# A change to a kernel

A Trainium2 kernel in Tile. Each change is traced through the code before it is run; then its result is given, and at the end why.

## The inputs

The reference program's inputs, by name, type and shape:

~~~text
x: float32 [1, 2048, 256]
ctx_2048: float32 [1, 1601, 512]
mask_S_fk1: float32 [2048]
mask_S_fk0: float32 [2048]
L0_xattn_Wq: float32 [256, 1024]
L0_xattn_Wk: float32 [512, 1024]
L0_xattn_Wv: float32 [512, 1024]
L0_xattn_Wo: float32 [1024, 256]
L0_xattn_bo: float32 [256]
L0_xattn_token_indices_A: int32 [2]
L0_xattn_token_indices_B: int32 [2]
L1_xattn_wq: float32 [256, 256]
L1_xattn_wk: float32 [512, 64]
L1_xattn_wv: float32 [512, 64]
L1_xattn_wo: float32 [256, 256]
L1_xattn_norm_w: float32 [256]
L2_xattn_Wq: float32 [256, 1024]
L2_xattn_Wk: float32 [512, 1024]
L2_xattn_Wv: float32 [512, 1024]
L2_xattn_Wo: float32 [1024, 256]
L2_xattn_bo: float32 [256]
L2_xattn_token_indices_A: int32 [2]
L2_xattn_token_indices_B: int32 [2]
L3_xattn_Wq: float32 [256, 1024]
L3_xattn_Wk: float32 [512, 1024]
L3_xattn_Wv: float32 [512, 1024]
L3_xattn_Wo: float32 [1024, 256]
L3_xattn_bo: float32 [256]
L3_xattn_token_indices_A: int32 [2]
L3_xattn_token_indices_B: int32 [2]
~~~

## The kernel

This version passes the check below. Parts that the changes do not touch are left out, as marked.

~~~python
from collections import deque, namedtuple
from contextlib import ExitStack
import concourse.bass as bass
import concourse.tile as tile
from concourse import mybir
from concourse.bass import ts
from concourse.masks import make_identity
from concourse._compat import with_exitstack
FP = mybir.dt.float32
BF = mybir.dt.bfloat16
I32 = mybir.dt.int32
AF = mybir.ActivationFunctionType
ALU = mybir.AluOpType
AX = mybir.AxisListType
PSUM = bass.MemoryType.PSUM
P = 128
QB = 512
SUPPRESS = 20.0
EPS = 1e-5
Piece = namedtuple("Piece", "run cost")
def spans(total, step):
    return [(a, min(step, total - a)) for a in range(0, total, step)]
@with_exitstack
def tile_cross_attention_stack(ctx: ExitStack, tc: tile.TileContext, t: dict, out: bass.AP):
    nc = tc.nc
    x, cond = t["x"], t["ctx_2048"]
    _, S, C = x.shape
    _, T, CT = cond.shape
    NQ = S // P
    NC = C // P
    NCT = CT // P
    NB = S // QB
    QT = QB // P
    TCH = spans(T, P)
    NT = len(TCH)
    TBK = spans(T, 512)
# ... lines 37 to 43 stand in the diff
    probs = ctx.enter_context(tc.tile_pool(name="probs", bufs=NP))
    work = ctx.enter_context(tc.tile_pool(name="work", bufs=2))
    small = ctx.enter_context(tc.tile_pool(name="small", bufs=2))
    dram = ctx.enter_context(tc.tile_pool(name="dram", bufs=1, space=bass.MemoryType.DRAM))
    ps_o = ctx.enter_context(tc.tile_pool(name="ps_o", bufs=1, space=PSUM))
    ps_m = ctx.enter_context(tc.tile_pool(name="ps_m", bufs=1, space=PSUM))
    scores_pools = ctx.enter_context(ExitStack())
    ident = const.tile([P, P], FP, name="ident")
    make_identity(nc, ident)
    ones = const.tile([P, P], FP, name="ones")
    nc.vector.memset(ones, 1.0)
    class Scores:
        turn = 0
        def by_pairs(self):
            scores_pools.close()
            self.pairs = scores_pools.enter_context(tc.tile_pool(name="ps_s", bufs=2, space=PSUM))
            self.third = scores_pools.enter_context(tc.tile_pool(name="ps_b", bufs=1, space=PSUM))
            self.banks = None
        def singly(self):
            scores_pools.close()
            self.pairs = self.third = None
            self.banks = scores_pools.enter_context(tc.tile_pool(name="ps_t", bufs=6, space=PSUM))
        def pair(self, shape=(2, QB)):
            return self.pairs.tile([P, *shape], FP, name="s")
        def b(self):
            return self.third.tile([P, 2, QB], FP, name="b")
        def heads(self, three):
            if self.banks:
                return [self.banks.tile([P, 1, QB], FP, name="t") for _ in range(2)]
            self.turn += 1
            return [self.b() if three and self.turn % 3 == 0 else self.pair()]
    psum = Scores()
    psum.by_pairs()
    xs = const.tile([P, NB, NC, QB], FP, name="xs")
# ... lines 78 to 85 left out
    NTOK = 4 * NL
# ... lines 87 to 101 left out
    def key_order(tok):
        N = NT + NTAIL
# ... lines 104 to 117 left out
        before = probs.tile(square, FP, name="p")
# ... lines 119 to 123 left out
        pair = probs.tile(square, FP, name="p")
        first = const.tile([P, NTOK], FP, name="first")
# ... lines 126 to 139 left out
        nc.vector.tensor_tensor(where, tok, rank, ALU.subtract)
        nc.vector.tensor_tensor(where, where, first, ALU.mult)
        nc.vector.tensor_scalar(keep, first, -4.0 * T, 4.0 * T, ALU.mult, ALU.add)
        nc.vector.tensor_tensor(where, where, keep, ALU.add)
        mine = small.tile([P, NTOK], FP, name="mine", bufs=1)
        nc.vector.tensor_tensor(mine, tok, first, ALU.mult)
        wide = [P, N, NTOK]
        def tokens_of(v):
            return v.rearrange("p (o j) -> p o j", o=1).to_broadcast(wide)
        def at_positions(v):
            return v.rearrange("p (n o) -> p n o", o=1).to_broadcast(wide)
        test = probs.tile(wide, FP, name="p")
        src = const.tile([P, N], FP, name="src")
        spec = probs.tile([P, N], FP, name="p")
        place = probs.tile([P, N], FP, name="p")
        nc.vector.tensor_tensor(test, at_positions(pos), tokens_of(where), ALU.is_ge)
        nc.vector.tensor_reduce(src, test, AX.X, ALU.add)
        nc.vector.tensor_tensor(src, src, pos, ALU.add)
        nc.vector.tensor_scalar(place, pos, count, float(T), ALU.add, ALU.subtract)
        nc.vector.scalar_tensor_tensor(src, place, 0.0, src, ALU.is_lt, ALU.mult)
        nc.vector.tensor_tensor(test, at_positions(place), tokens_of(rank), ALU.is_equal)
        nc.vector.tensor_tensor(test, test, tokens_of(mine), ALU.mult)
        nc.vector.tensor_reduce(spec, test, AX.X, ALU.add)
        nc.vector.tensor_tensor(src, src, spec, ALU.add)
# ... lines 164 to 176 stand in the diff
        for c in range(4 * i, min(4 * i + 4, NT)):
            a, n = TCH[c]
            rows = probs.tile([P, CT], FP, name="p")
            nc.gpsimd.indirect_dma_start(
                out=rows[:n, :], out_offset=None, in_=cond[0],
                in_offset=bass.IndirectOffsetOnAxis(ap=src_rows[:n, c : c + 1], axis=0),
            )
            pt = psum.pair((NCT, P))
            for k in range(NCT):
                nc.tensor.transpose(pt[:, k, :n], rows[:n, ts(k, P)], ident[:n, :n])
            for k, ct in zip(range(0, NCT, 2), tiles):
                to = ct[:, :, a - a0 : a - a0 + n]
                if k:
                    nc.vector.tensor_copy(to, pt[:, k : k + 2, :n])
                else:
# ... lines 192 to 198 stand in the diff
    bias_rows = const.tile([P, S], BF, name="bias_rows")
    def three_parts(src, shape, put):
        rest = src
        for i in range(2):
            part = small.tile([P, *shape], BF, name=f"part{i}")
            nc.vector.tensor_copy(part, rest)
            nc.vector.tensor_copy(put(i), part)
            less = small.tile([P, *shape], FP, name=f"less{i}")
            nc.vector.tensor_tensor(less, rest, part, ALU.subtract)
            rest = less
        nc.vector.tensor_copy(put(2), rest)
    def token_rows():
        masks = probs.tile([P, 2, NQ], FP, name="p")
        with nc.allow_non_contiguous_dma(reason="2048 values of a mask, once"):
            nc.sync.dma_start(out=masks[:, 0, :], in_=t["mask_S_fk1"].rearrange("(n p) -> p n", p=P))
            nc.sync.dma_start(out=masks[:, 1, :], in_=t["mask_S_fk0"].rearrange("(n p) -> p n", p=P))
        nc.vector.tensor_scalar(masks, masks, -1.0, 1.0, ALU.mult, ALU.add)
        nc.vector.tensor_scalar(masks, masks, -SUPPRESS, None, ALU.mult)
        bias_cols = probs.tile([P, QT, P], FP, name="p")
# ... lines 218 to 221 left out
        row_of = small.tile([P, 2], FP, name="row_of", bufs=1)
# ... lines 223 to 227 left out
        for b in range(NB):
# ... lines 229 to 233 left out
            pt = ps_m.tile([P, QT, P], FP, name="pm")
# ... lines 235 to 237 left out
        for l in range(NL):
            marks = probs.tile([P, 2, NTAIL], FP, name="p")
            for to, j in ((0, 0), (1, 2)):
# ... lines 241 to 244 left out
                nc.vector.scalar_tensor_tensor(
                    marks[:, to, :], src_tail, tok[:, 4 * l + j + 1 : 4 * l + j + 2],
                    marks[:, to, :], ALU.is_equal, ALU.max,
# ... lines 248 to 250 left out
            nc.vector.tensor_scalar(tail_keys[l], only, row_of[:, 0:1], None, ALU.mult)
            nc.vector.scalar_tensor_tensor(
                tail_keys[l], marks[:, 1, :], row_of[:, 1:2], tail_keys[l], ALU.mult, ALU.add
            )
    bo_of = []
    with nc.allow_non_contiguous_dma(reason="columns of 256 values"):
        for name in masked_names:
            bo_of.append(const.tile([P, NC], FP, name="bo_" + name))
            nc.gpsimd.dma_start(out=bo_of[-1], in_=t[name + "bo"].rearrange("(k p) -> p k", p=P))
    normw = const.tile([P, NC], FP, name="normw")
    with nc.allow_non_contiguous_dma(reason="one column of 256 values"):
        nc.gpsimd.dma_start(out=normw, in_=t["L1_xattn_norm_w"].rearrange("(k p) -> p k", p=P))
    QUARTERS = (0, 32, 64, 96)
    den_rows = const.tile([P, 4], FP, name="den_rows")
    one_row = const.tile([P, 1], FP, name="one_row")
    sel = const.tile([64, 4, 4, 32], FP, name="sel")
    nc.gpsimd.memset(sel, 0.0)
    for h, r in enumerate(QUARTERS):
        nc.gpsimd.tensor_copy(den_rows[:, h : h + 1], ident[:, r + 16 : r + 17])
        nc.gpsimd.tensor_copy(
# ... lines 271 to 277 stand in the diff
        BLOCKS, HEADS = 8, 2
        SUBS = [(0, 1)]
        def __init__(self, l):
            self.l, self.name = l, masked_names[l]
        def load(self, n):
            u = Block()
            u.layer, u.n = self, n
            u.kT = u.v = None
            u.wq = weights.tile([P, NC, P], FP, name="wq")
            u.wk = weights.tile([P, NCT, P], FP, name="wk", bufs=1)
            u.wv = weights.tile([P, NCT, P], FP, name="wv", bufs=1)
            for to, w in ((u.wq, "Wq"), (u.wk, "Wk"), (u.wv, "Wv")):
                nc.sync.dma_start(
                    out=to,
                    in_=t[self.name + w][:, ts(n, P)].rearrange("(k p) f -> p k f", p=P),
                )
            return u
        def load_wo(self, u):
            u.wo = weights.tile([P, C], FP, name="wo")
            nc.sync.dma_start(out=u.wo, in_=t[self.name + "Wo"][ts(u.n, P), :])
        def projections(self, u):
# ... lines 299 to 321 stand in the diff
        def own_values(self, u):
# ... lines 323 to 340 stand in the diff
        name = "L1_xattn_"
        ks = vs = None
        def load(self, n):
            u = Block()
            u.layer, u.n = self, n
            u.kT = u.v = None
            if n == 0:
                self.wk = weights.tile([P, NCT, 64], FP, name="wk", bufs=1)
                self.wv = weights.tile([P, NCT, 64], FP, name="wv", bufs=1)
                for to, w in ((self.wk, "wk"), (self.wv, "wv")):
                    nc.sync.dma_start(
                        out=to, in_=t[self.name + w].rearrange("(k p) f -> p k f", p=P)
                    )
            u.wq = weights.tile([P, NC, 4, 32], FP, name="wq")
            nc.gpsimd.memset(u.wq, 0.0)
            with nc.allow_non_contiguous_dma(reason="16 columns of a head at a time"):
                for k in range(NC):
                    nc.sync.dma_start(
                        out=u.wq[:, k, :, :16],
                        in_=t[self.name + "wq"][ts(k, P), ts(n, 64)].rearrange(
# ... lines 361 to 363 left out
            for k in range(NC):
                nc.gpsimd.tensor_scalar(
                    u.wq[:, k], u.wq[:, k], normw[:, k : k + 1], None, ALU.mult
                )
            return u
        def load_wo(self, u):
            u.wo = weights.tile([P, C], FP, name="wo")
            nc.gpsimd.memset(u.wo, 0.0)
            for h, r in enumerate(QUARTERS):
                nc.sync.dma_start(
                    out=u.wo[r : r + 16, :],
                    in_=t[self.name + "wo"][64 * u.n + 16 * h : 64 * u.n + 16 * h + 16, :],
                )
        def projections(self, u):
            if u.n:
                return None
# ... lines 380 to 402 stand in the diff
                if u.kT is None:
                    u.kT = heads.tile([P, T], FP, name="kT")
                pk = ps_m.tile([P, QB], FP, name="pm")[:, :n]
                nc.tensor.matmul(
                    pk, sel[:, u.n].rearrange("p h d -> p (h d)"), self.ks[:, a : a + n],
                    start=True, stop=True,
                )
                nc.scalar.activation(u.kT[:, a : a + n], pk, AF.Identity, bias=one_row)
            return [Piece(lambda a=a, n=n: spread(a, n), n / 512) for a, n in TBK]
        def own_values(self, u):
            def spread():
                u.v = heads.tile([P, NT, 32], FP, name="v")
                nc.gpsimd.memset(u.v, 0.0)
                nc.gpsimd.memset(u.v[:, :, 16:17], 1.0)
                for c0, n, m in ((0, NT - 1, P), (NT - 1, 1, TCH[-1][1])):
                    nc.gpsimd.tensor_copy(
                        u.v[:m, c0 : c0 + n, :16], self.vs[:m, c0 : c0 + n, ts(u.n, 16)]
                    )
# ... lines 421 to 439 stand in the diff
        for k in range(NC):
            for q in range(QT):
                nc.tensor.transpose(pt[:, k, ts(q, P)], x_rows[b][:, q, ts(k, P)], ident)
        nc.scalar.copy(xs[:, b, 0, :], pt[:, 0, :])
        nc.vector.tensor_copy(xs[:, b, 1, :], pt[:, 1, :])
    def keep(l, b):
        nc.sync.dma_start(out=xT_dram[l][b], in_=xs[:, b])
    def norm_factors(l, b):
        held = {}
        def squares():
            held["x"] = work.tile([P, NC, QB], FP, name="xT")
            nc.scalar.activation(held["x"], xs[:, b], AF.Square)
        def rms():
            pt = ps_m.tile([P, QT], FP, name="pm")
            for q in range(QT):
                for k in range(NC):
                    nc.tensor.matmul(
# ... lines 457 to 467 stand in the diff
        ]
    def rows_out(b):
        pt = psum.pair((QT, C))
        for q in range(QT):
            for k in range(NC):
                nc.tensor.transpose(pt[:, q, ts(k, P)], xs[:, b, k, ts(q, P)], ident)
        rows = work.tile([P, QT, C], FP, name="ct", bufs=3)
        half = QT // 2
        nc.scalar.copy(rows[:, :half, :], pt[:, :half, :])
        nc.vector.tensor_copy(rows[:, half:, :], pt[:, half:, :])
        for q0 in (0, half):
            nc.sync.dma_start(
                out=out[0, b * QB + q0 * P : b * QB + (q0 + half) * P, :].rearrange(
                    "(n p) c -> p n c", p=P
                ),
                in_=rows[:, q0 : q0 + half, :],
            )
    def columns(q):
        return slice(q, QB, QT)
    def on_all_partitions(cols, to):
        n = cols.shape[1]
        rows = dram.tile([4, P, QT], FP, name="cols", bufs=4)[:n]
        with nc.allow_non_contiguous_dma(reason="1024 values, four at a time"):
            nc.sync.dma_start(out=rows.rearrange("h p q -> p h q"), in_=cols)
        for tile_, heads_ in to:
            src = rows[heads_].rearrange("(o h) p q -> o (h p q)", o=1)
            nc.sync.dma_start(out=tile_, in_=src.to_broadcast(tile_.shape))
    class Unit:
        def __init__(self, l, u, b, sub):
            self.l, self.u, self.b, self.sub = l, u, b, sub
            self.layer = u.layer
            self.pair = self.layer.SUBS[sub]
            self.masked = isinstance(self.layer, Masked)
            self.p = [None] * NT
# ... lines 502 to 504 left out
        def transposed_x(self):
            if self.masked and self.u.n == 0:
                return xs[:, self.b]
            xt = work.tile([P, NC, QB], FP, name="xT")
            nc.sync.dma_start(out=xt, in_=xT_dram[self.l][self.b])
            return xt
        def masked_scores(self, c):
            a, m = TCH[c]
            s = psum.pair()
            for h in range(2):
                r = self.rows(h)
                nc.tensor.matmul(
                    s[:m, h, :], self.u.kT[r, a : a + m], self.q[r, :],
                    start=True, stop=(a != TAIL),
                )
            if a == TAIL:
                for h in range(2):
                    r = self.rows(h)
                    nc.tensor.matmul(
                        s[:m, h, :], tail_keys[self.layer.l][r, :], bias_rows[r, ts(self.b, QB)],
                        start=False, stop=True,
                    )
            p = self.p[c] = probs.tile([P, 2, QB], FP, name="p")
            nc.scalar.copy(p[:m], s[:m])
            if c == 1:
                self.top = work.tile([P, 2, QB], FP, name="top", bufs=1)
                nc.vector.tensor_tensor(self.top, s, self.p[0], ALU.max)
            elif c:
                nc.vector.tensor_tensor(self.top[:m], s[:m], self.top[:m], ALU.max)
        def row_maxima(self, i, h, s):
            full = QT * (NK - 1)
            r = self.rows(h)
            if i < full:
                q, k = divmod(i, NK - 1)
                todo = [(q, *TBK[k], 0)]
            else:
                todo = [(q, TAIL, NTAIL, q * NTAIL) for q in range(QT)]
            for q, a, n, at in todo:
                nc.tensor.matmul(
                    s[:, at : at + n], self.q[r, columns(q)], self.u.kT[r, a : a + n],
                    start=True, stop=True,
                )
                yield
        def row_maximum(self, i, h, s):
            if i == 0 and h == 2:
                self.top = small.tile([P, 4, QT, NK], FP, name="row_top")
            of = slice(h, h + s.shape[1])
            q, k = divmod(i, NK - 1)
            if q < QT:
                nc.vector.tensor_reduce(self.top[:, of, q, k : k + 1], s, AX.X, ALU.max)
            else:
                nc.vector.tensor_reduce(
                    self.top[:, of, :, NK - 1],
                    s[:, :, : QT * NTAIL].rearrange("p h (q k) -> p h q k", k=NTAIL),
                    AX.X, ALU.max,
                )
        def maxima(self):
            ntop = small.tile([P, len(self.pair), QT], FP, name="ntop")
            if self.masked:
                pt = psum.pair((2, QT, P))
                for h in range(2):
                    for q in range(QT):
                        nc.tensor.transpose(pt[:, h, q, :], self.top[:, h, columns(q)], ident)
                nc.vector.tensor_reduce(ntop, pt, AX.X, ALU.max, negate=True)
                self.spread = work.tile([P, 2, QB], FP, name="spread", bufs=1)
                on_all_partitions(
                    ntop, [(self.spread.rearrange("n h q -> n (h q)"), slice(0, 2))]
                )
            else:
                nc.vector.tensor_reduce(ntop, self.top, AX.X, ALU.max, negate=True)
                on_all_partitions(
                    ntop,
                    [(self.q[r + 16 : r + 17, :], slice(h, h + 1)) for h, r in enumerate(QUARTERS)],
                )
        def maxima_spread(self):
            self.less = psum.b()
            nc.scalar.copy(self.less, self.spread)
        def subtract(self, c):
            m = TCH[c][1]
            nc.vector.tensor_tensor(self.p[c][:m], self.p[c][:m], self.less[:m], ALU.add)
        def masked_exp(self, c):
            m = TCH[c][1]
            p = self.p[c]
            nc.scalar.activation(p[:m], p[:m], AF.Exp)
            if c == 0:
                self.sums = work.tile([P, 2, QB], FP, name="sums")
                nc.gpsimd.tensor_copy(self.sums, p)
            else:
                nc.gpsimd.tensor_tensor(self.sums[:m], self.sums[:m], p[:m], ALU.add)
        def scores_again(self, c, h, s):
            a, m = TCH[c]
            r = self.rows(h)
            nc.tensor.matmul(
                s[:m], self.u.kT[r, a : a + m], self.q[r, :], start=True, stop=True
            )
            yield
        def grouped_exp(self, c, h, s):
            m = TCH[c][1]
            if h % 2 == 0:
                p = probs.tile([P, 2, QB], FP, name="p")
                self.p[c] = (self.p[c] or ()) + (p,)
            of = slice(h % 2, h % 2 + s.shape[1])
            nc.scalar.activation(self.p[c][h // 2][:m, of, :], s[:m], AF.Exp)
        def values(self, c, part=None):
            u = self.u
            _, m = TCH[c]
            if c == 0 and not part:
                self.po = ps_o.tile([P, QB], FP, name="po")
            for h in range(len(self.pair)):
                r = self.rows(h)
                if self.masked:
                    to, v, p = self.po[r, :], u.v[:m, c, r], self.p[c][:m, h, :]
                else:
                    at = ts(part, QB // 2)
                    to, v = self.po[r, at], u.v[:m, c, :]
                    p = self.p[c][h // 2][:m, h % 2, at]
                nc.tensor.matmul(
                    to, v, p, start=(c == 0 and not part), stop=(c == NT - 1 and part != 0)
                )
            if c == NT - 1 and part != 0:
                self.oT = work.tile([P, QB], FP, name="oT", bufs=1)
                nc.scalar.copy(self.oT, self.po)
# ... lines 627 to 629 left out
        def denominators(self):
            rden = small.tile([P, len(self.pair), QT], FP, name="rden")
            if self.masked:
                h = 0
                for pt in psum.heads(False):
                    of = range(h, h + pt.shape[1])
                    pt = pt.rearrange("p h (q k) -> p h q k", k=P)
                    for h in of:
                        for q in range(QT):
                            nc.tensor.transpose(
                                pt[:, h - of[0], q, :], self.sums[:, h, columns(q)], ident
                            )
                    h += 1
                    nc.vector.tensor_reduce(rden[:, of[0] : h, :], pt, AX.X, ALU.add)
                nc.vector.reciprocal(rden, rden)
            else:
                pd = ps_m.tile([P, QT, 4], FP, name="pm")
                for q in range(QT):
                    nc.tensor.matmul(
                        pd[:, q, :], self.oT[:, columns(q)], den_rows, start=True, stop=True
                    )
                nc.vector.reciprocal(rden, pd.rearrange("p q h -> p h q"))
            self.by = work.tile([P, QB], FP, name="by", bufs=1)
            on_all_partitions(
                rden,
                [(self.by[self.rows(h)], slice(h, h + 1)) for h in range(len(self.pair))],
# ... lines 656 to 676 stand in the diff
    src_rows, src_tail = key_order(tok)
    units = []
    for i, (l, n) in enumerate(blocks):
        for b in range(NB):
            for sub in range(len(layers[l].SUBS)):
                units.append((i, b, sub))
    of = {}
    def unit_of(k):
        if k not in of:
            i, b, sub = units[k]
            of[k] = Unit(blocks[i][0], made[blocks[i]], b, sub)
        return of[k]
    for b in range(NB):
        first_x(b)
        keep(0, b)
        if b == 0:
            for _, piece in layers[0].query_pieces(unit_of(0)):
                piece.run()
# ... lines 695 to 701 stand in the diff
    class Pieces:
        def __init__(self):
            self.fill, self.later = deque(), deque()
            self.due = {}
            self.credit = 0.0
        def at(self, step, found):
# ... lines 708 to 714 stand in the diff
            while self.fill and self.credit >= self.fill[0].cost / 2:
                piece = self.fill.popleft()
                piece.run()
                self.credit -= piece.cost
        def release(self):
            self.fill.extend(self.later)
            self.later.clear()
        def flush(self):
            self.release()
            while self.fill:
                self.fill.popleft().run()
        def left(self):
            return sum(piece.cost for queue in (self.fill, self.later) for piece in queue)
    pieces = Pieces()
    def start_block(i):
        if i + 1 == len(blocks):
            return
        l, n = blocks[i + 1]
        layer = layers[l]
        nxt = made[l, n] = layer.load(n)
        loads, held = deque(), {}
# ... lines 736 to 750 stand in the diff
        second += layer.own_values(nxt)
        grouped = i and not isinstance(layers[blocks[i - 1][0]], Masked)
        (pieces.later if grouped else pieces.fill).extend(first)
        pieces.later.extend(second)
    def after(k):
        i, b, _ = units[k]
        l, n = blocks[i]
        if n + 1 < layers[l].BLOCKS or not of[k].last:
            return []
        if l + 1 == len(layers):
            return [(9, Piece(lambda: rows_out(b), 1.0))]
# ... lines 762 to 839 stand in the diff
        if ins.engine in (nc.tensor.engine, nc.scalar.engine, nc.vector.engine):
            if ins.engine in last:
                tc.add_manual_dep(ins, last[ins.engine].name, order, reason="written order")
            last[ins.engine] = ins
_PARTS = {
    "L0_xattn_": ["Wq", "Wk", "Wv", "Wo", "bo", "token_indices_A", "token_indices_B"],
    "L1_xattn_": ["wq", "wk", "wv", "wo", "norm_w"],
    "L2_xattn_": ["Wq", "Wk", "Wv", "Wo", "bo", "token_indices_A", "token_indices_B"],
    "L3_xattn_": ["Wq", "Wk", "Wv", "Wo", "bo", "token_indices_A", "token_indices_B"],
}
_INS = ["x", "ctx_2048", "mask_S_fk1", "mask_S_fk0"] + [p + n for p, ns in _PARTS.items() for n in ns]
def kernel(**inputs):
# ... lines 852 to 858 left out
    for name in _INS:
        a = _np.ascontiguousarray(inputs[name])
        arrays[f"in_{name}_dram"] = a
        aps[name] = nc.dram_tensor(
            f"in_{name}_dram", a.shape, _mybir.dt.from_np(a.dtype), kind="ExternalInput"
        ).ap()
    shape = arrays["in_x_dram"].shape
# ... lines 866 to 870 left out
~~~

## The check

Each version is built for the chip and then run in the instruction-level simulator with its race detector on. The run must end, and the outputs must be finite and agree with the reference within bounds. A version can fail by a data race, a semaphore race, a deadlock, NaN or inf, wrong values, a read of memory that it has not written, or a refusal by the build. The simulator fills memory that was never written with NaN and refuses most reads of bytes that still belong to an earlier tile. Tile gives a tile its slot at its first write; tiles of one tag take their slots in the order in which the code first writes them, while other ready work may be reordered; a deadlock over slots is found when the kernel is built. The race detector takes semaphore waits and drains, with what follows from them, as order. Queue order serves between TensorE's matmuls and transposes, except in the row-tile case below; on another engine it does not order a compute instruction's write after an earlier compute instruction's read, whatever the distance. It also counts as data races, when nothing orders them, two engines on one PSUM bank and 32-partition quadrant, reads included; two matmuls from different row tiles of one tiling mode into one bank and quadrant; and two Pool instructions in which different Q7 cores both read or both write the same 16 partitions, the cores being counted from each operand's start partition. A wait on an engine's compute instruction covers its earlier compute instructions. Most reads of SBUF or PSUM bytes last written under another tensor's name are refused, padding included.

## Change 1, to the kernel above

~~~diff
--- before.py
+++ after.py
@@ -37,7 +37,7 @@
     NK = len(TBK)
     TAIL, NTAIL = TBK[-1]
     masked_names = ["L0_xattn_", "L2_xattn_", "L3_xattn_"]
-    NP = 21
+    NP = 22
     const = ctx.enter_context(tc.tile_pool(name="const", bufs=1))
     weights = ctx.enter_context(tc.tile_pool(name="weights", bufs=2))
     heads = ctx.enter_context(tc.tile_pool(name="heads", bufs=2))
@@ -164,13 +164,14 @@
         rows = const.tile([P, NT], I32, name="src_rows")
         nc.vector.tensor_copy(rows, src[:, :NT])
         return rows, src[:, NT:]
+    def width(c):
+        return sum(m for _, m in TCH[c : c + 2])
     def context_slice(c, held):
         a = TCH[c][0]
-        n = sum(m for _, m in TCH[c : c + 2])
+        n = width(c)
         ct = work.tile([P, NCT, 2 * P], FP, name="ct", bufs=3)
         nc.sync.dma_start(out=ct[:, :, :n], in_=ctxT_dram[:, :, a : a + n])
-        for d in range(len(TCH[c : c + 2])):
-            held[c + d] = lambda k, d=d: ct[:, k, d * P : (d + 1) * P]
+        held[c] = lambda k: ct[:, k, :n]
     def first_context_slice(i):
         tiles = [probs.tile([P, 2, 512], FP, name="p") for _ in range(NCT // 2)]
         a0, n0 = TBK[i]
@@ -192,7 +193,9 @@
                     nc.scalar.copy(to, pt[:, k : k + 2, :n])
         for k, ct in zip(range(0, NCT, 2), tiles):
             nc.sync.dma_start(out=ctxT_dram[:, k : k + 2, a0 : a0 + n0], in_=ct[:, :, :n0])
-        return lambda c, k: tiles[k // 2][:, k % 2, TCH[c][0] - a0 : TCH[c][0] - a0 + P]
+        return lambda c, k: tiles[k // 2][
+            :, k % 2, TCH[c][0] - a0 : TCH[c][0] - a0 + width(c)
+        ]
     RA, RB, RE = 0, 3, 6
     HALVES = (0, 64)
     tail_keys = [const.tile([P, NTAIL], BF, name=f"tail_keys{l}") for l in range(NL)]
@@ -271,7 +274,19 @@
             sel[:, :, h, :16], ident[:64, :64].rearrange("p (g d) -> p g d", d=16)
         )
     nc.vector.tensor_reduce(one_row, den_rows, AX.X, ALU.add)
-    factors = const.tile([P, NB, QB], FP, name="factors")
+    factors = dram.tile([NB, P, QT], FP, name="factors")
+    def two_values(v, wv, c, ct):
+        f = wv.shape[2]
+        chunks = TCH[c : c + 2]
+        m = chunks[0][1]
+        pv = ps_m.tile([P, QB // P, P], FP, name="pm")
+        for d, (_, md) in enumerate(chunks):
+            for k in range(NCT):
+                nc.tensor.matmul(
+                    pv[:md, d, :f], ct(k)[:, d * P : d * P + md], wv[:, k, :],
+                    start=(k == 0), stop=(k == NCT - 1),
+                )
+        nc.scalar.copy(v[:m, c : c + len(chunks), :], pv[:m, : len(chunks), :f])
     class Block:
         pass
     class Masked:
@@ -299,23 +314,15 @@
             def keys(c, ct):
                 if u.kT is None:
                     u.kT = heads.tile([P, T], FP, name="kT")
-                a, m = TCH[c]
-                pk = ps_m.tile([P, QB], FP, name="pm")[:, :m]
+                a, n = TCH[c][0], width(c)
+                pk = ps_m.tile([P, QB], FP, name="pm")[:, :n]
                 for k in range(NCT):
-                    nc.tensor.matmul(
-                        pk, u.wk[:, k, :], ct(k)[:, :m], start=(k == 0), stop=(k == NCT - 1)
-                    )
-                nc.scalar.copy(u.kT[:, a : a + m], pk)
+                    nc.tensor.matmul(pk, u.wk[:, k, :], ct(k), start=(k == 0), stop=(k == NCT - 1))
+                nc.scalar.copy(u.kT[:, a : a + n], pk)
             def values(c, ct):
                 if u.v is None:
                     u.v = heads.tile([P, NT, P], FP, name="v")
-                m = TCH[c][1]
-                pv = ps_m.tile([P, QB], FP, name="pm")[:m, :P]
-                for k in range(NCT):
-                    nc.tensor.matmul(
-                        pv, ct(k)[:, :m], u.wv[:, k, :], start=(k == 0), stop=(k == NCT - 1)
-                    )
-                nc.scalar.copy(u.v[:m, c, :], pv)
+                two_values(u.v, u.wv, c, ct)
             return keys, values
         def own_keys(self, u):
             return []
@@ -323,18 +330,15 @@
             return []
         def query_pieces(self, unit):
             xt = unit.transposed_x()
-            half = QB // 2
-            def queries(j):
-                if j == 0:
-                    unit.q = heads.tile([P, QB], FP, name="q", bufs=3)
-                part = ts(j, half)
-                pq = ps_m.tile([P, QB], FP, name="pm")[:, :half]
+            def queries():
+                unit.q = heads.tile([P, QB], FP, name="q", bufs=3)
+                pq = ps_m.tile([P, QB], FP, name="pm")
                 for k in range(NC):
                     nc.tensor.matmul(
-                        pq, unit.u.wq[:, k, :], xt[:, k, part], start=(k == 0), stop=(k == NC - 1)
+                        pq, unit.u.wq[:, k, :], xt[:, k, :], start=(k == 0), stop=(k == NC - 1)
                     )
-                nc.scalar.mul(unit.q[:, part], pq, 64 ** -0.5)
-            return [(7 + j, Piece(lambda j=j: queries(j), 1.0)) for j in range(2)]
+                nc.scalar.mul(unit.q, pq, 64 ** -0.5)
+            return [(7, Piece(queries, 2.0))]
     class Grouped:
         BLOCKS = 4
         SUBS = [(0, 1, 2, 3)]
@@ -380,23 +384,17 @@
             def keys(c, ct):
                 if self.ks is None:
                     self.ks = heads.tile([64, T], FP, name="ks", bufs=1)
-                a, m = TCH[c]
-                pk = ps_m.tile([P, QB], FP, name="pm")[:64, :m]
+                a, n = TCH[c][0], width(c)
+                pk = ps_m.tile([P, QB], FP, name="pm")[:64, :n]
                 for k in range(NCT):
                     nc.tensor.matmul(
-                        pk, self.wk[:, k, :], ct(k)[:, :m], start=(k == 0), stop=(k == NCT - 1)
+                        pk, self.wk[:, k, :], ct(k), start=(k == 0), stop=(k == NCT - 1)
                     )
-                nc.scalar.copy(self.ks[:, a : a + m], pk)
+                nc.scalar.copy(self.ks[:, a : a + n], pk)
             def values(c, ct):
                 if self.vs is None:
                     self.vs = heads.tile([P, NT, 64], FP, name="vs", bufs=1)
-                m = TCH[c][1]
-                pv = ps_m.tile([P, QB], FP, name="pm")[:m, :64]
-                for k in range(NCT):
-                    nc.tensor.matmul(
-                        pv, ct(k)[:, :m], self.wv[:, k, :], start=(k == 0), stop=(k == NCT - 1)
-                    )
-                nc.scalar.copy(self.vs[:m, c, :], pv)
+                two_values(self.vs, self.wv, c, ct)
             return keys, values
         def own_keys(self, u):
             def spread(a, n):
@@ -421,19 +419,19 @@
             return [Piece(spread, 0.0)]
         def query_pieces(self, unit):
             xt = unit.transposed_x()
-            half = QB // 2
-            def queries(j):
-                if j == 0:
-                    unit.q = heads.tile([P, QB], FP, name="q", bufs=3)
-                part = ts(j, half)
-                pq = ps_m.tile([P, QB], FP, name="pm")[:, :half]
+            factor = work.tile([P, QB], FP, name="factor")
+            src = factors[unit.b].rearrange("p q -> (p q)").rearrange("(o n) -> o n", o=1)
+            nc.sync.dma_start(out=factor, in_=src.to_broadcast((P, QB)))
+            def queries():
+                unit.q = heads.tile([P, QB], FP, name="q", bufs=3)
+                pq = ps_m.tile([P, QB], FP, name="pm")
                 for k in range(NC):
                     nc.tensor.matmul(
-                        pq, unit.u.wq[:, k].rearrange("p h d -> p (h d)"), xt[:, k, part],
+                        pq, unit.u.wq[:, k].rearrange("p h d -> p (h d)"), xt[:, k, :],
                         start=(k == 0), stop=(k == NC - 1),
                     )
-                nc.vector.tensor_tensor(unit.q[:, part], pq, factors[:, unit.b, part], ALU.mult)
-            return [(7 + j, Piece(lambda j=j: queries(j), 1.0)) for j in range(2)]
+                nc.vector.tensor_tensor(unit.q, pq, factor, ALU.mult)
+            return [(7, Piece(queries, 2.0))]
     layers = [Masked(0), Grouped(), Masked(1), Masked(2)]
     def first_x(b):
         pt = psum.pair()
@@ -457,11 +455,12 @@
                         pt[:, q : q + 1], held["x"][:, k, columns(q)], ones[:, :1],
                         start=(k == 0), stop=(k == NC - 1),
                     )
-            by = small.tile([P, 1, QT], FP, name="factor")
-            nc.vector.tensor_scalar(by[:, 0, :], pt, 16.0 / C, 16.0 * EPS, ALU.mult, ALU.add)
+            by = small.tile([P, QT], FP, name="rms")
+            nc.vector.tensor_scalar(by, pt, 16.0 / C, 16.0 * EPS, ALU.mult, ALU.add)
             nc.scalar.activation(by, by, AF.Sqrt)
             nc.vector.reciprocal(by, by)
-            on_all_partitions(by, [(factors[:, b, :], slice(0, 1))])
+            with nc.allow_non_contiguous_dma(reason="512 values, four at a time"):
+                nc.sync.dma_start(out=factors[b], in_=by)
         return [
             (9, Piece(lambda: keep(l, b), 0.0)), (9, Piece(squares, 0.0)),
             (10, Piece(rms, 1.5)),
@@ -656,21 +655,29 @@
             )
         def divide(self):
             nc.gpsimd.tensor_tensor(self.oT, self.oT, self.by, ALU.mult)
-        def project(self, k):
-            py = ps_m.tile([P, QB], FP, name="pm")
-            nc.tensor.matmul(py, self.u.wo[:, ts(k, P)], self.oT, start=True, stop=True)
-            to = xs[:, self.b, k, :]
-            if self.masked and self.u.n == self.layer.BLOCKS - 1:
-                bo = bo_of[self.layer.l][:, k : k + 1]
-                nc.vector.scalar_tensor_tensor(to, py, bo, to, ALU.add, ALU.add)
-            else:
-                nc.vector.tensor_tensor(to, py, to, ALU.add)
+        def project(self):
+            k = 0
+            for py in psum.heads(False):
+                of = range(k, k + py.shape[1])
+                for k in of:
+                    nc.tensor.matmul(
+                        py[:, k - of[0], :], self.u.wo[:, ts(k, P)], self.oT, start=True, stop=True
+                    )
+                k += 1
+                if self.masked and self.u.n == self.layer.BLOCKS - 1:
+                    for j in of:
+                        bo, to = bo_of[self.layer.l][:, j : j + 1], xs[:, self.b, j, :]
+                        nc.vector.scalar_tensor_tensor(
+                            to, py[:, j - of[0], :], bo, to, ALU.add, ALU.add
+                        )
+                else:
+                    to = xs[:, self.b, of[0] : k, :]
+                    nc.vector.tensor_tensor(to, py, to, ALU.add)
         def finish(self):
-            found = [
+            return [
                 (2 if self.masked else 1, Piece(self.denominators, 1.0)),
-                (5, Piece(self.divide, 0.0)),
+                (5, Piece(self.divide, 0.0)), (8, Piece(self.project, 2.0)),
             ]
-            return found + [(7 + k, Piece(lambda k=k: self.project(k), 1.0)) for k in range(NC)]
     blocks = [(l, n) for l, layer in enumerate(layers) for n in range(layer.BLOCKS)]
     tok = token_numbers()
     made = {(0, 0): layers[0].load(0)}
@@ -695,7 +702,7 @@
     keys, values = layers[0].projections(made[0, 0])
     for i in range(NK):
         ct = first_context_slice(i)
-        for c in range(4 * i, min(4 * i + 4, NT)):
+        for c in range(4 * i, min(4 * i + 4, NT), 2):
             keys(c, lambda k: ct(c, k))
             values(c, lambda k: ct(c, k))
     layers[0].load_wo(made[0, 0])
@@ -708,7 +715,7 @@
             for steps, piece in found:
                 self.due.setdefault(step + steps, []).append(piece)
         def step(self, step, share, cost):
-            self.credit = max(min(self.credit + share - cost, 1.5), -1.5)
+            self.credit = max(min(self.credit + share - cost, 2.5), -2.5)
             for piece in self.due.pop(step, ()):
                 piece.run()
                 self.credit -= piece.cost
@@ -736,15 +743,15 @@
         def chunks(make, cost):
             def piece(c):
                 make(c, held[c])
-                if (c % 2 or c == NT - 1) and loads:
+                if loads:
                     loads.popleft()()
             loads.extend(lambda c=c: context_slice(c, held) for c in range(0, NT, 2))
-            return [Piece(lambda c=c: piece(c), cost(TCH[c][1])) for c in range(NT)]
+            return [Piece(lambda c=c: piece(c), cost(c)) for c in range(0, NT, 2)]
         makers = layer.projections(nxt)
         first, second = [], []
         if makers:
-            first = chunks(makers[0], lambda m: m / P)
-            second = chunks(makers[1], lambda m: 1.0)
+            first = chunks(makers[0], lambda c: width(c) / P)
+            second = chunks(makers[1], lambda c: float(len(TCH[c : c + 2])))
             for _ in range(3):
                 loads.popleft()()
         first += layer.own_keys(nxt)
@@ -762,78 +769,106 @@
         if isinstance(layers[l + 1], Masked):
             return [(9, Piece(lambda: keep(l + 1, b), 0.0))]
         return norm_factors(l + 1, b)
-    DELAY, LAG = 4, 1
+    DELAY, LAG = 5, 2
     N = len(units) * NT
-    grouped = [k for k in range(len(units)) if not isinstance(layers[blocks[units[k][0]][0]], Masked)]
-    grouped_from, grouped_to = (grouped[0] + 1, DELAY), (grouped[-1] + 1, 0)
-    for step in range(N + NT + DELAY + LAG + 16):
-        ka, ca = divmod(step, NT)
-        kb, cb = divmod(step - NT - DELAY, NT)
-        kv, cv = divmod(step - NT - DELAY - LAG, NT)
-        scoring = unit_of(ka) if ka < len(units) else None
-        exping = of[kb] if 0 <= kb < len(units) else None
-        valuing = of[kv] if 0 <= kv < len(units) else None
-        if scoring:
-            i, b, sub = units[ka]
-            place = b * len(scoring.layer.SUBS) + sub
-            if place == ca == 0:
+    class Step:
+        def __init__(self, step):
+            self.step = step
+            self.ka, self.ca = divmod(step, NT)
+            kb, self.cb = divmod(step - NT - DELAY, NT)
+            self.kv, self.cv = divmod(step - NT - DELAY - LAG, NT)
+            self.scoring = unit_of(self.ka) if self.ka < len(units) else None
+            self.exping = of[kb] if 0 <= kb < len(units) else None
+            self.valuing = of[self.kv] if 0 <= self.kv < len(units) else None
+        def begin(self):
+            if not self.scoring or self.ca:
+                return
+            i, b, sub = units[self.ka]
+            place = b * len(self.scoring.layer.SUBS) + sub
+            if place == 0:
                 pieces.flush()
                 start_block(i)
-            if place == 2 and ca == 0 and i + 1 < len(blocks):
+            if place == 2 and i + 1 < len(blocks):
                 layers[blocks[i + 1][0]].load_wo(made[blocks[i + 1]])
-        top = of[ka - 1] if 0 < ka <= len(units) and ca < DELAY else None
-        if (ka, ca) == grouped_from:
-            psum.singly()
-        if (ka, ca) == grouped_to:
-            psum.by_pairs()
-        three = not (exping and exping.masked) and not (top and top.masked and ca == DELAY - 1)
-        if step == 3:
-            token_rows()
-        if exping and exping.masked:
-            exping.subtract(cb)
-        if scoring and scoring.masked:
-            scoring.masked_scores(ca)
-        if exping and exping.masked:
-            exping.masked_exp(cb)
-        if top and ca == 0:
-            top.maxima()
-        if valuing and valuing.masked:
-            valuing.values(cv)
-        if top and top.masked and ca == DELAY - 1:
-            top.maxima_spread()
-        for part in range(2):
-            tops = psum.heads(three) if scoring and not scoring.masked else []
-            exps = psum.heads(three) if exping and not exping.masked else []
-            of_tops, of_exps = 2 * (1 - part), 2 * part
+        def end(self):
+            if self.scoring and self.ca == 5 and self.ka + 1 < len(units):
+                ahead = unit_of(self.ka + 1)
+                pieces.at(self.step - self.ca, ahead.layer.query_pieces(ahead))
+            if self.valuing and self.cv == NT - 1:
+                k = self.kv
+                pieces.at(self.step, self.valuing.finish() + after(k))
+                if units[k + 1 : k + 2] and units[k + 1][0] != units[k][0]:
+                    pieces.release()
+            share = cost = 0.0
+            if self.scoring:
+                per_block = NB * len(self.scoring.layer.SUBS)
+                i, b, sub = units[self.ka]
+                left = per_block - (b * len(self.scoring.layer.SUBS) + sub) - self.ca / NT
+                own = 7.0 if self.scoring.masked else 5.0
+                share = (pieces.left() + own * left) / (NT * left)
+                cost = 1.0 if self.scoring.masked and self.ca == NT - 1 else 0.0
+            pieces.step(self.step, share, cost)
+        def grouped(self, three):
             def bank(tiles, j):
                 return tiles[j][:, 0, :] if len(tiles) == 2 else tiles[0][:, j, :]
-            going = []
-            for j in range(2):
-                if tops:
-                    going.append(scoring.row_maxima(ca, of_tops + j, bank(tops, j)))
-                if exps:
-                    going.append(exping.scores_again(cb, of_exps + j, bank(exps, j)))
-            while going:
-                going = [of_head for of_head in going if next(of_head, going) is None]
-            for j, tile_ in enumerate(tops):
-                scoring.row_maximum(ca, of_tops + j, tile_)
-            for j, tile_ in enumerate(exps):
-                exping.grouped_exp(cb, of_exps + j, tile_)
-            if valuing and not valuing.masked:
-                valuing.values(cv, part)
-        if scoring and ca == 5 and ka + 1 < len(units):
-            ahead = unit_of(ka + 1)
-            pieces.at(step - ca, ahead.layer.query_pieces(ahead))
-        if valuing and cv == NT - 1:
-            pieces.at(step, valuing.finish() + after(kv))
-            if units[kv + 1 : kv + 2] and units[kv + 1][0] != units[kv][0]:
-                pieces.release()
-        share = 0.0
-        if scoring:
-            units_left = NB * len(scoring.layer.SUBS) - place - ca / NT
-            own = 6.0 if scoring.masked else 5.0
-            share = (pieces.left() + own * units_left) / (NT * units_left)
-        pieces.step(step, share, 1.0 if top and top.masked and ca == 0 else 0.0)
+            scoring = self.scoring if self.scoring and not self.scoring.masked else None
+            exping = self.exping if self.exping and not self.exping.masked else None
+            valuing = self.valuing if self.valuing and not self.valuing.masked else None
+            for part in range(2):
+                tops = psum.heads(three) if scoring else []
+                exps = psum.heads(three) if exping else []
+                of_tops, of_exps = 2 * (1 - part), 2 * part
+                going = []
+                for j in range(2):
+                    if tops:
+                        going.append(scoring.row_maxima(self.ca, of_tops + j, bank(tops, j)))
+                    if exps:
+                        going.append(exping.scores_again(self.cb, of_exps + j, bank(exps, j)))
+                while going:
+                    going = [of_head for of_head in going if next(of_head, going) is None]
+                for j, tile_ in enumerate(tops):
+                    scoring.row_maximum(self.ca, of_tops + j, tile_)
+                for j, tile_ in enumerate(exps):
+                    exping.grouped_exp(self.cb, of_exps + j, tile_)
+                if valuing:
+                    valuing.values(self.cv, part)
+    def masked(unit):
+        return unit and unit.masked
+    for first in range(0, N + NT + DELAY + LAG + 16, 2):
+        pair = [Step(first), Step(first + 1)]
+        if any(masked(x.scoring) for x in pair):
+            if psum.banks:
+                psum.by_pairs()
+        elif pair[0].exping and not pair[0].exping.masked and not psum.banks:
+            psum.singly()
+        three = not any(masked(x.exping) for x in pair)
+        for x in pair:
+            x.begin()
+        if first == 4:
+            token_rows()
+        for x in pair:
+            if masked(x.exping):
+                if x.cb == 0 and x is pair[1]:
+                    x.exping.maxima_spread()
+                x.exping.subtract(x.cb)
+        for x in pair:
+            if masked(x.scoring):
+                x.scoring.masked_scores(x.ca)
+        for x in pair:
+            if masked(x.exping):
+                x.exping.masked_exp(x.cb)
+        kn, cn = divmod(first + 2 - NT - DELAY, NT)
+        if cn == 0 and 0 <= kn < len(units) and of[kn].masked:
+            of[kn].maxima_spread()
+        for x in pair:
+            if masked(x.valuing):
+                x.valuing.values(x.cv)
+        for x in pair:
+            x.grouped(three)
+            x.end()
+        for x in pair:
+            if x.scoring and x.ca == NT - 1:
+                x.scoring.maxima()
     last = {}
     order = mybir.DependencyInfo(mybir.DependencyClass.NoSync, mybir.DependencyReason.DATA)
     for ins in nc.cur_bb.bb.instructions:
~~~

### Trace

1. The hunks in order.
- NP 21→22 (tag "p").
- `width(c)`; `held[c]` now covers two context chunks.
- `first_context_slice` returns the same width.
- `factors` moves from SBUF to DRAM; `two_values` is added on tag "pm".
- Keys and values run by chunk pairs; queries become one 512-wide piece.
- Grouped queries load `factor` (work, 2 slots) by DMA.
- `norm_factors` writes `factors[b]`.
- `project` moves from "pm" to `psum.heads(False)`.
- The first loop steps by 2; the credit clamp is 2.5; loads and costs go by pairs.
- DELAY 4→5, LAG 1→2; the main loop runs two steps at a time, with new places for `singly`, `by_pairs`, `three`, `maxima`, `maxima_spread` and `grouped`.

2. Sizes. The mask comment says 2048 values, so S = 2048 and NB = 4. In `row_maxima`, `full = QT * (NK - 1)` steps plus one tail step are driven by ca in 0..NT-1, so NT = 4(NK-1)+1, which is odd. NT = 17 is used below as the example. Masked layers have 8 blocks and Grouped has 4, with one sub each: units 0–31 are masked, 32–47 grouped, and 48 onward masked.

3. Does chunk pairing mis-size the tail? In `two_values`, c = 0 gives chunks of 128 and 128, so m = 128 and d = 0, 1. c = 14 gives the same. c = 16 gives one chunk with m = NTAIL. The slice `ct(k)[:, d * P : d * P + md]` stays inside `width(c)`. Only `pv[:m, :len(chunks), :f]` is copied, all of it written. For the first block with i = 4, `range(16, 17, 2)` gives c = 16 only. The two d groups sit in one bank and run one after the other: the second group's start clears bits, not data, as the Trainium skill's PSUM page states, and the first group has already finished. This closes. `keys` writes at most 256 columns of one bank.

4. Are `factors` bytes written before they are read, in matching order? `by[p, q]` holds column p*4+q, because `columns(q)` is `slice(q, QB, QT)`. Flattening "p q" gives that order. For time, unit 28+b ends its values at step 24+17(28+b)+16, and rms is due 10 later, at 17(30+b)+16. The read for unit 32+b is issued at 17(31+b)+5 = 17(30+b)+22, which is later. The DRAM tile carries the dependency under one name. Space: 8 KiB leaves const, 4 KiB joins probs and 4 KiB joins work, so growth is nil.

5. Does `project` index properly with both tile forms? With a pair tile, `of` = range(0, 2), k ends at 2, and `xs[:, b, 0:2, :]` meets [P, 2, 512]. With two single banks, `of` = range(0, 1) and then range(1, 2), with k = 1 and then 2. Each matmul fills one bank. VectorE takes one PSUM input. Closed.

6. Pool switches. `singly` comes when exping is first grouped: unit 32 at step 22+544 = 566, an even step, with scoring on unit 33, which is grouped. The last `less` reads belong to unit 31 and are written in the previous pair. `by_pairs` comes at step 48*17 = 816, the first masked scoring. The pool budget is 1+1+4+2 = 8 or 1+1+6 = 8 banks.

7. Who holds tag "b"? It has one slot: `tc.tile_pool(name="ps_b", bufs=1, space=PSUM)`. `maxima_spread` does `self.less = psum.b()` and writes it at once with `nc.scalar.copy`. `subtract(c)` reads it for every c, so it stays live for the unit's NT steps. For masked after masked and an even kn, the pair first runs the old unit's last subtract and then spreads the new one. For an odd kn, the spread comes after `pair[0]`'s subtract. Both orders free the slot in time.

8. Can the grouped path ask for "b" while `less` is live? `heads(three)` takes `self.b()` when `three and self.turn % 3 == 0`. The old guard had `not (top and top.masked and ca == DELAY - 1)`; the new line is only `three = not any(masked(x.exping) for x in pair)`. The boundary to test is kn = 48. Its cb = 0 falls at NT+5+48*NT, which is even for any odd NT; with 17 it is 838. So the pair at first = 836 satisfies `cn == 0`, and `of[48].maxima_spread()` is written there.

9. The rest of that pair. Steps 836 and 837 have kb = 47 with cb = 15 and 16, a grouped unit. Scoring is unit 49 with ca = 3 and 4, masked, so the pair pools are in use. No exping is masked, so three is True. After the spread, `x.grouped(three)` runs for both steps: `tops` is empty and `exps = psum.heads(three)` is called once per part, four calls in all.

10. Could the four calls miss a multiple of 3? Only extra `heads` calls in `x.end()` could shift the turn. `project` of unit 46 was due at 822+8 = 830, and unit 47 has cv = 13 and 14 here, so it finishes at 839. Grouped denominators, queries, keys and values use "pm". So no call intervenes, four consecutive turns contain a multiple of 3, and `self.b()` is certainly taken after `less`.

11. What does that tile wait for? It is next in tag "b", so its first matmul in `scores_again` needs the slot that `less` holds, released only after unit 48's `subtract(16)`. The closing loop chains TensorE and VectorE each in written order by `add_manual_dep`. `subtract(2)` stands after the VectorE max of unit 49's `masked_scores` in pair 838, which reads scores from matmuls written after the blocked one on TensorE. So matmul → last subtract → max → later matmul → the blocked matmul: a cycle that no timing opens.

12. Weighing. The chunk, factor and project changes close. The one-slot "b" tag at the grouped-to-masked boundary forms a cycle on every schedule, since kn = 12*NB is even and NT odd. Nothing earlier in the trace was found to refuse the kernel. The forecast is a deadlock over slots, reported when the kernel is built.

Verdict before the run: it deadlocks (chance of passing: 4 in 100).

### Result

The version deadlocked.

~~~text
DeadlockException: Deadlock detected!
Tile wo_16424 (needed by I-16425, InstDMACopy from kernel.py::312) is waiting for a slot of tag 'wo' (without tag= or offset=, a tile's tag is its name) of pool 'weights' (bufs=2); all of that tag's slots are held by wo_12619, wo_14657.
Tile wq_16922 (needed by I-16925, InstDMACopy from kernel.py::305) is waiting for a slot of tag 'wq' (without tag= or offset=, a tile's tag is its name) of pool 'weights' (bufs=2); all of that tag's slots are held by wq_13628, wq_15762.
Tile wk_16923 (needed by I-16926, InstDMACopy from kernel.py::305) is waiting for a slot of tag 'wk' (without tag= or offset=, a tile's tag is its name) of pool 'weights' (bufs=1); all of that tag's slots are held by wk_15763.
Tile ct_16302 (needed by I-16303, InstDMACopy from kernel.py::173) is waiting for a slot of tag 'ct' (without tag= or offset=, a tile's tag is its name) of pool 'work' (bufs=3); all of that tag's slots are held by ct_15768, ct_15770, ct_15772.
Tile wv_16924 (needed by I-16927, InstDMACopy from kernel.py::305) is waiting for a slot of tag 'wv' (without tag= or offset=, a tile's tag is its name) of pool 'weights' (bufs=1); all of that tag's slots are held by wv_15764.
Tile xT_17256 (needed by I-17257, InstDMACopy from kernel.py::508) is waiting for a slot of tag 'xT' (without tag= or offset=, a tile's tag is its name) of pool 'work' (bufs=2); all of that tag's slots are held by xT_16787, xT_17024.
Tile b_16240 (needed by I-16241, InstMatmult from kernel.py::596) is waiting for a slot of tag 'b' (without tag= or offset=, a tile's tag is its name) of pool 'ps_b' (bufs=1); all of that tag's slots are held by b_16220.
If the tiles on a line above must be live at the same time, raise bufs= for their tag or give some of them another tag.
  line 902, in kernel: with _tile.TileContext(nc) as tc:
~~~

## Trying a fix

Steps 8 to 11 found this fault. In the message, matmul I-16241 needs b_16240, the grouped scores tile, while b_16220, the tile of `maxima_spread`, holds the only slot of tag 'b'. The repair is to make `three` false in any pair that spreads ahead.

~~~diff
--- before.py
+++ after.py
@@ -842,5 +842,7 @@
         elif pair[0].exping and not pair[0].exping.masked and not psum.banks:
             psum.singly()
-        three = not any(masked(x.exping) for x in pair)
+        kn, cn = divmod(first + 2 - NT - DELAY, NT)
+        spreads = cn == 0 and 0 <= kn < len(units) and of[kn].masked
+        three = not spreads and not any(masked(x.exping) for x in pair)
         for x in pair:
             x.begin()
@@ -858,6 +860,5 @@
             if masked(x.exping):
                 x.exping.masked_exp(x.cb)
-        kn, cn = divmod(first + 2 - NT - DELAY, NT)
-        if cn == 0 and 0 <= kn < len(units) and of[kn].masked:
+        if spreads:
             of[kn].maxima_spread()
         for x in pair:
~~~

The boundary pair now takes its grouped scores from tag "s", so `less` alone holds "b" until its last subtract. Two "s" slots must serve both parts, as they do with `three` false elsewhere. The tightest remaining count is tag "p": masked tiles and grouped pairs can exceed 22 at this boundary, but the next grouped values free slots without needing the waiting copies. A race hidden by the build failure is the remaining risk; a pass is likely. Chance of passing: 83 in 100.

The patched version passed the check.

The patched version passed: the deadlock is gone, and no hidden fault showed in the simulator; it was not run on a chip. The patch cures the fault for the check. In the pair that spreads ahead, grouped scores give up the "b" slot and share the two "s" slots. The forecast's count for tag "p" depends on NT, and no run tested it alone. No other printed place needs mending.

## Why change 1 failed

The rule that decides the case is that a slot of a tag stays with its tile until that tile's last use, and "b" has one slot. A wait for such a slot deadlocks when that last use itself depends on the waiting instruction, as the last `subtract` does here through the written order of TensorE and VectorE. It comes from the pool's `bufs=1` and the message. Before the change, `three` excluded the step that called `maxima_spread`, through `top.masked and ca == DELAY - 1`. The change moved the call but carried over only the test on `exping`.

On a chip. The build stops while the instructions are being ordered, so no program exists and nothing reaches a chip.

The trace in hindsight. The forecast was right, and steps 8 to 11 decided it. Step 6 holds in its order: the last `less` reads of unit 31 are written in the pair before `singly`.

NT = 17 was only an example, and it does not fit the kernel. By the end of a pair's masked copies, NT + DELAY + LAG = NT + 7 tiles of tag "p" must be live together, since the next values need exps written after those copies. That is 24 for NT = 17, against 22 slots, so the masked units could not have run. With NT = 4(NK-1)+1 the count allows at most 13. The step numbers of the trace shift with it, but the parity argument needs only odd NT, since kn = 12*NB is always even.

Step 10's order of `heads` calls leans partly on left-out lines, yet four consecutive turns always include a multiple of 3. The patched version settles steps 3 to 5 for the simulator.

To carry over. When a loop is regrouped and a long-lived tile's first write moves earlier, re-derive every guard that kept other users off its slot while the release could stand behind them, and test it at the boundaries, such as the one where the unit kind changes.
